# A change to a kernel

A Trainium2 kernel in raw Bass. Each change is traced through the code before it is run; then its result is given, and at the end why.

## The inputs

From the reference program:

~~~python
kernel_name = 'mk_prb_d1_jaxref_r8_b4c78d'
_drawn_inputs = setup_inputs
def setup_inputs(seed: int=0):
    np.random.seed(seed)
    _w = jnp.asarray
    def _L0_attn_setup():
        import jax, jax.numpy as jnp
        import numpy as np
        B, S, HID = (2, 256, 512)
        H, P, N, G, K = (128, 64, 128, 8, 4)
        INTER = H * P
        CONV_DIM = INTER + 2 * G * N
        CHUNK = 128
        EPS = 1e-05
        DT_MIN, DT_MAX = (0.0, 100.0)
        def _segsum(a):
            c = a.shape[-1]
            s = jnp.cumsum(a, axis=-1)
            diff = s[..., :, None] - s[..., None, :]
            mask = jnp.tril(jnp.ones((c, c), dtype=bool))
            return jnp.where(mask, diff, -jnp.inf)
        key = jax.random.key(seed)
        ks = jax.random.split(key, 4)
        proj = INTER + CONV_DIM + H
        return {'x': jax.random.normal(ks[0], (B, S, HID), jnp.float32), 'in_proj_w': jax.random.normal(ks[1], (proj, HID), jnp.float32) * 0.02, 'conv_w': jax.random.normal(ks[2], (CONV_DIM, 1, K), jnp.float32) * 0.2, 'conv_b': jnp.zeros((CONV_DIM,), jnp.float32), 'dt_bias': jnp.ones((H,), jnp.float32), 'A_log': jnp.log(jnp.arange(1, H + 1, dtype=jnp.float32)), 'D': jnp.ones((H,), jnp.float32), 'norm_w': jnp.ones((INTER,), jnp.float32), 'out_proj_w': jax.random.normal(ks[3], (HID, INTER), jnp.float32) * 0.02}
    _L0_attn_in = _L0_attn_setup()
    def _L0_ffn_setup():
        import jax, jax.numpy as jnp
        import numpy as np
        R = 16
        ALPHA = 32
        SCALING = ALPHA / R
        E = 8
        TOP_K = 2
        key = jax.random.key(seed)
        ks = jax.random.split(key, 5)
        B, S, D = (4, 256, 512)
        x = jax.random.normal(ks[0], (B, S, D), dtype=jnp.float32)
        base_W = jax.random.normal(ks[1], (D, D), dtype=jnp.float32) * 0.02
        router_W = jax.random.normal(ks[2], (E, D), dtype=jnp.float32) * 0.02
        lora_A = jax.random.normal(ks[3], (E, D, R), dtype=jnp.float32) * 0.02
        lora_B = jax.random.normal(ks[4], (E, R, D), dtype=jnp.float32) * 0.02
        return {'x': x, 'base_W': base_W, 'router_W': router_W, 'lora_A': lora_A, 'lora_B': lora_B}
    _L0_ffn_in = _L0_ffn_setup()
    _d = {'L0_attn_x': _L0_attn_in['x'], 'L0_attn_in_proj_w': _L0_attn_in['in_proj_w'], 'L0_attn_conv_w': _L0_attn_in['conv_w'], 'L0_attn_conv_b': _L0_attn_in['conv_b'], 'L0_attn_dt_bias': _L0_attn_in['dt_bias'], 'L0_attn_A_log': _L0_attn_in['A_log'], 'L0_attn_D': _L0_attn_in['D'], 'L0_attn_norm_w': _L0_attn_in['norm_w'], 'L0_attn_out_proj_w': _L0_attn_in['out_proj_w'], 'L0_ffn_base_W': _L0_ffn_in['base_W'], 'L0_ffn_router_W': _L0_ffn_in['router_W'], 'L0_ffn_lora_A': _L0_ffn_in['lora_A'], 'L0_ffn_lora_B': _L0_ffn_in['lora_B']}
    _x0 = _d['L0_attn_x']
    _d['L0_attn_x'] = jax.random.normal(jax.random.fold_in(jax.random.key(seed), 1), (1, 1024, 512), dtype=_x0.dtype)
    del _x0
    return _d
def setup_inputs(seed=0):
    import zlib
    import numpy as np
    out = dict(_drawn_inputs(seed))
    spreads = {'L0_attn_conv_b': (0.0, 0.1),
     'L0_attn_dt_bias': (1.0, 0.6),
     'L0_attn_D': (1.0, 0.2),
     'L0_attn_norm_w': (1.0, 0.2)}
    factors = {'L0_attn_A_log': 8.0, 'L0_ffn_router_W': 2.736}
    for name, (base, spread) in spreads.items():
        noise = np.random.default_rng([zlib.crc32(name.encode()), seed]).standard_normal(out[name].shape)
        drawn = base * np.exp(spread * noise) if base else spread * noise
        out[name] = jnp.asarray(drawn.astype(out[name].dtype))
    for name, factor in factors.items():
        out[name] = (out[name] * factor).astype(out[name].dtype)
    return out
~~~

## The kernel

This version passes the check below. Parts that the changes do not touch are left out, as marked.

~~~python
import numpy as np
import concourse.bass as bass
from concourse import mybir
from contextlib import ExitStack
def mamba_moe_block_kernel(nc, x, wa, wg, wo, wdt, cw, cbias, nw, dtb, alog, dvec, wbase, wrt, wla, wlb,
                           ident_c, tri_c, ex_c, out):
    f32, f32r, bf16, u32 = (mybir.dt.float32, mybir.dt.float32r, mybir.dt.bfloat16, mybir.dt.uint32)
    ALU, ACT, AX = mybir.AluOpType, mybir.ActivationFunctionType, mybir.AxisListType
    T, NS, NC, NB = 1024, 16, 8, 8
    M = NS * NC
    EPS = 1e-5
    acc_d = nc.dram_tensor("acc_d", [NC, 128, 512], f32, kind="Internal").ap()
    part_d = nc.dram_tensor("part_d", [NC, 128, 512], f32, kind="Internal").ap()
    acr_d = nc.dram_tensor("acr_d", [NS, NC, 8, 128], f32, kind="Internal").ap()
    sct_d = nc.dram_tensor("sct_d", [NC, 128, NS, 4, 8], f32, kind="Internal").ap()
    eal_d = nc.dram_tensor("eal_d", [NS, 8, NC], f32, kind="Internal").ap()
    tiles = [("dt",), ("la",)]
    for s in range(NS):
        if s % 2 == 0:
            tiles += [("B", s), ("C", s)]
        tiles += [("H", s, j) for j in range(4)]
    def chan(t):
        if t[0] == "H":
            return 4 * t[1] + t[2]
        return (64 if t[0] == "B" else 72) + t[1] // 2
    def wtile(t):
        return wdt if t[0] == "dt" else wla if t[0] == "la" else wa[chan(t)]
    ctiles = tiles[2:]
    tile_no = {t: i for i, t in enumerate(ctiles)}
    slot_halves = {m: [] for m in range(M + 1)}
    for s in range(1, NS):
        ks = [2 * i + u for i, t in enumerate(ctiles) if t[1] == s for u in range(2)]
        for c, n in enumerate((2, 1, 1, 2, 2, 1, 1, 2) if s % 2 == 0 else (1,) * 8):
            slot_halves[8 * (s - 1) + c], ks = ks[:n], ks[n:]
    jobs = [("X", i, (i,)) for i in range(8)] + [("DT", 0, (4,)), ("DT", 1, (5,)), ("LG", 0, (6,)), ("LG", 1, (7,))]
    jobs += [("LA", 0, (4,)), ("LGt", 0, (5,)), ("LA", 1, (6,)), ("A", 0, (0, 1)), ("WT", 0, (7,)), ("WT", 1, (4,))]
    jobs += [("WX", 0, (5,)), ("WX", 1, (6,))] + [("F", i, (4 + i % 4,)) for i in range(4)] + [("A", 1, (2, 3))]
# ... lines 38 to 40 left out
    def in_turn(kind, i):
        turn[0] += 1
        return (kind, i, (5 + turn[0] % 3,))
# ... lines 44 to 60 left out
    before = {}
    in_bank = {}
    for kind, i, banks in jobs:
        before[kind, i] = {in_bank[b] for b in banks if b in in_bank}
        in_bank.update({b: (kind, i) for b in banks})
    def n7(m):
        return 7 * (m // 8) + m % 8 + 1
    def n0(m):
        return 7 * (m // 8) + m % 8
    def ngc(m):
        return 8 * (m // 16) + m % 8 + 1
    def nsa(m):
        return 6 * (m // 8) + m % 8
    ctx = ExitStack()
    with ctx:
        def sb(name, shape, dt=f32):
            return ctx.enter_context(nc.sbuf_tensor(name, shape, dt))
        def sem(name):
            return ctx.enter_context(nc.semaphore(name))
# ... lines 80 to 83 left out
        Cx = sb("Cx", [128, T])
        CH = sb("CH", [128, T], f32r)
        CL = sb("CL", [128, T], f32r)
        GH = sb("GH", [128, 4, 512], f32r)
        GL = sb("GL", [128, 4, 512], f32r)
        OH = sb("OH", [128, 4, 512], f32r)
        OL = sb("OL", [128, 4, 512], f32r)
        TS = sb("TS", [128, 4, 512])
        AR = [sb(f"AR{i}", [128, 4, 128]) for i in range(2)]
        AH = [sb(f"AH{i}", [128, 4, 128], f32r) for i in range(2)]
        AL = [sb(f"AL{i}", [128, 4, 128], f32r) for i in range(2)]
        Gt = sb("Gt", [128, NC, 128])
        BH = sb("BH", [128, NC, 128], f32r)
        BL = sb("BL", [128, NC, 128], f32r)
        SC = [sb(f"SC{i}", [128, NC, 4, 8]) for i in range(2)]
        EA = [sb(f"EA{i}", [128, 8, NC]) for i in range(2)]
        AB = [sb(f"AB{i}", [128, 8, 128]) for i in range(2)]
        EM = [sb(f"EM{i}", [128, 1024]) for i in range(2)]
        xch = [sb(f"xch{i}", [128, 512]) for i in range(2)]
        dxh = sb("dxh", [128, 512])
        DH = sb("DH", [128, 512], f32r)
        DL = sb("DL", [128, 512], f32r)
        dhs = [sb(f"dhs{i}", [128, 512]) for i in range(2)]
        yb = sb("yb", [128, 512])
        sq = sb("sq", [128, 512], bf16)
        gTh = sb("gTh", [128, 4, 128], f32r)
        gTl = sb("gTl", [128, 4, 128], f32r)
        S = sb("S", [128, 512])
        SH = sb("SH", [128, 512], f32r)
        SL = sb("SL", [128, 512], f32r)
        Sa = sb("Sa", [128, 512])
        pl = [sb(f"pl{i}", [128, 512]) for i in range(2)]
        al = [sb(f"al{i}", [128, 512]) for i in range(2)]
        ident = sb("ident", [128, 128])
        tri = sb("tri", [128, 128])
        Dbc = sb("Dbc", [128, 128])
        cwt = sb("cwt", [128, 80, 4])
        cbt = sb("cbt", [128, 80])
# ... lines 122 to 124 left out
        sqs = sb("sqs", [128, 2, NC])
        rst = sb("rst", [128, NC, 2])
        mhalf = sb("mhalf", [128, 1])
# ... lines 128 to 133 left out
        nmr = sb("nmr", [128, NC])
        ealt = sb("ealt", [128, NC])
        io8 = sb("io8", [128, 8])
        sm = sb("sm", [128, NC, 5])
        P = ctx.enter_context(nc.psum_tensor("P", [128, NB, 512], f32))
        Q = [hsX[1][:, j, :] for j in range(4)] + [EM[0][:, :]]
        midT, lgT, Qe = (hsX[0][:, j, :] for j in (1, 2, 3))
        lb = S
        pre = Gt[:, :, :].rearrange("p c l -> p (c l)")
        ones, exw = pre[:, 0:128], pre[:, 128:256]
        lg, pr, mx8, ixf = (pre[:, 256 + 64 * i:320 + 64 * i].rearrange("p (t e) -> p t e", t=NC) for i in range(4))
        ix8 = pre[:, 512:576].bitcast(u32).rearrange("p (t e) -> p t e", t=NC)
        wd = pre[:, 576:768].rearrange("p (b t e) -> p b t e", b=3, t=NC)
        E = P[:, 2:4, :].rearrange("p b (h l) -> p (b h) l", h=4)
        x_in = [sem(f"x_in{i}") for i in range(NC)]
        cst_in, prm_in, ts_in, acr_st, eal_st = (
# ... lines 150 to 155 left out
        pl_in = [sem(f"pl_in{i}") for i in range(2)]
# ... lines 157 to 165 left out
            sem(n) for n in ("mx_", "ix_", "wd_", "wtp", "wdT_", "wxp", "mt", "dtv", "ac", "dec"))
        s_eac, s_ealt, s_edec, s_wdec, s_f, s_acc0, s_scp, s_scc = (
            sem(n) for n in ("eac", "ealt_", "edec", "wdec", "fp", "acc0", "scp", "scc"))
        s_a, s_tap, s_conv, s_x = (sem(n) for n in ("ap_", "tap", "conv", "xs_"))
        s_t, s_gap, s_exp, s_bg, s_gb, s_bh, s_ch, s_bl, s_cl = (
            sem(n) for n in ("tp_", "gap", "exp", "bgp", "gb", "bh_", "ch_", "bl_", "cl_"))
        s_xch, s_dxh, s_dh, s_dl, s_dhs, s_sa, s_m, s_sl, s_sh = (
            sem(n) for n in ("xch_", "dxh_", "dh_", "dl_", "dhs_", "sa_", "m_", "sl_", "sh_"))
        s_gt, s_sg, s_gtr, s_gth, s_gtl, s_sq, s_v, s_rst = (
            sem(n) for n in ("gtp", "sg_", "gtr", "gth", "gtl", "sq_", "v_", "rst_"))
        s_stp, s_st, s_off, s_t1, s_tp, s_y, s_t2, s_g, s_o, s_pl, s_plb, s_al, s_oh, s_ol = (
            sem(n) for n in ("stp", "st_", "offp", "t1", "tpl", "yp", "t2", "g_", "op", "pl_", "plb", "al_", "oh_", "ol_"))
        te, se, ve, pe_, sp = nc.tensor, nc.scalar, nc.vector, nc.gpsimd, nc.sync
        freed = {
            "X": lambda i: [(s_xl, i + 1)], "DT": lambda u: [(s_z, u + 1)], "LG": lambda u: [(s_lgt, u + 1)],
            "LA": lambda u: [(s_mid, u + 1)], "LGt": lambda i: [(s_lg, 1)], "A": lambda i: [(s_conv, 3 * i + 3)],
            "WT": lambda u: [(s_wdt, u + 1)], "WX": lambda u: [(s_mt, u + 1)], "F": lambda i: [(s_acc0, i + 1)],
            "SC": lambda c: [(s_scc, c + 1)],
            "T": lambda m: [(s_dhs, m + 1)],
            "BG": lambda m: [(s_gb, ngc(m))], "GT": lambda m: [(s_g, m + 1)],
            "GTr": lambda m: [(s_gtl, m + 1)], "O": lambda m: [(s_plb if m // 8 % 2 else s_pl, ngc(m))],
            "St": lambda m: [(s_st, n7(m))], "Off": lambda m: [(s_t1, n0(m))], "Y": lambda m: [(s_t2, m + 1)],
        }
        def bank(kind, i):
            return P[:, at[kind, i][0], :]
        def pair(kind, i):
            b0 = at[kind, i][0]
            return P[:, b0:b0 + 2, :].rearrange("p b n -> p (b n)")
        def banks_free(kind, i):
            for what, n in sorted(before[kind, i]):
                for event, count in freed[what](n):
                    te.wait_ge(event, count)
        def as_f(t):
            return t.bitcast(f32)
        def mm3(o, ops, first=True, last=True):
            n = len(ops)
            for i, (ah_, al_, bh_, bl_) in enumerate(ops):
                te.matmul(o, ah_, bh_, start=(first and i == 0), stop=False)
                te.matmul(o, ah_, bl_, start=False, stop=False)
                r = te.matmul(o, al_, bh_, start=False, stop=(last and i == n - 1))
            return r
        def half(u):
            return slice(u * 512, (u + 1) * 512)
        def tok(c):
            return slice(c * 128, (c + 1) * 128)
        xs = [pl[0], pl[1], al[0], al[1], Sa, dhs[0], dxh, yb]
        sct_b = (xch[0], xch[1], EM[1][:, 0:512], EM[1][:, 512:1024], S, pl[0], pl[1], al[0])
        def tile_out(i):
            t = ctiles[i]
            return Bx[:, :] if t[0] == "B" else Cx[:, :] if t[0] == "C" else hsX[t[1] % 2][:, t[2], :]
        def XN(ti):
            return hsX[1][:, ti // 2, (ti % 2) * 512:(ti % 2) * 512 + 512]
        def bc(v):
            return v.unsqueeze(2).broadcast_to([128, 8, 64])
        def h8(t):
            return t.rearrange("p (h d) -> p h d", h=8)
# ... lines 222 to 244 left out
        def pe_gate(m):
            s, c = divmod(m, 8)
            banks_free("GT", m)
            o = bank("GT", m)
            for k in range(4):
                te.wait_ge(s_gl, 4 * (1 + s) + k + 1)
                r = mm3(o, [(xh[:, k, tok(c)], xl[:, k, tok(c)], GH[:, k, :], GL[:, k, :])], first=k == 0, last=k == 3)
            r.then_inc(s_gt, 1)
# ... lines 253 to 366 left out
        def act_ring(i):
            if i >= len(tiles):
                return
            se.wait_ge(ring_in[i % 2], 16 * (i // 2 + 1))
            if i >= 2:
                se.wait_ge(*((s_dt, 2), (s_la, 2))[i - 2] if i < 4 else (s_a, i - 3))
                se.wait_ge(ring_lo, i - 1)
            se.activation(AH[i % 2][:, :, :], AR[i % 2][:, :, :], ACT.Copy).then_inc(ring_hi, 1)
        def act_tap(i):
            n, t = chan(ctiles[i]), ctiles[i]
            se.wait_ge(s_a, i + 1)
            if t[0] == "H" and t[1] > 1:
                se.wait_ge(s_t, 8 * (t[1] - 1))
            elif t[0] != "H" and t[1] > 0:
                se.wait_ge(s_bg, 4 * t[1])
                se.wait_ge(s_ch, 4 * t[1])
                se.wait_ge(s_cl, 4 * t[1])
            se.activation(tile_out(i), pair("A", i), ACT.Identity, bias=cbt[:, n:n + 1], scale=cwt[:, n, 3:4]).then_inc(s_tap, 1)
        def act_silu(i):
            se.wait_ge(s_conv, 3 * i + 3)
            se.activation(tile_out(i), tile_out(i), ACT.Silu).then_inc(s_x, 1)
        def act_gate_hi(s):
            se.wait_ge(ts_in, 16 * (2 + 2 * s))
            for k in range(4):
                se.activation(GH[:, k, :], TS[:, k, :], ACT.Copy).then_inc(s_gh, 1)
        def act_front(m):
            s, c = divmod(m, 8)
            if s % 2 == 0:
                se.wait_ge(s_bg, ngc(m))
                if s and c != 7:
                    se.wait_ge(s_stp, n7(m - 8))
                if s and c:
                    se.wait_ge(s_off, n0(m - 8))
                se.activation(BH[:, c, :], bank("BG", m)[:, 0:128], ACT.Copy).then_inc(s_bh, 1)
                se.activation(CH[:, tok(c)], Cx[:, tok(c)], ACT.Copy).then_inc(s_ch, 1)
            se.wait_ge(rows_in[m % 2], 16 * (m // 2 + 1))
            se.wait_ge(sc_in[s % 2], 32 * (s // 2 + 1))
            if m:
                se.wait_ge(s_m, m)
            else:
                se.wait_ge(s_conv, 18)
            for h in range(8):
                r = se.activation(E[:, h, :], AB[m % 2][:, h, :], ACT.Relu, bias=SC[s % 2][:, c, 3, h:h + 1], scale=-1.0)
            r.then_inc(s_gap, 1)
            se.wait_ge(s_gap, m + 1)
            se.activation(E[:, :, :], E[:, :, :], ACT.Exp, scale=-1.0).then_inc(s_exp, 1)
        def act_state_hi(m):
            if m % 8:
                se.wait_ge(s_st, n0(m))
                if n0(m) > 1:
                    se.wait_ge(s_off, n0(m) - 1)
                    se.wait_ge(s_sl, n0(m) - 1)
                se.activation(SH[:, :], S[:, :], ACT.Copy).then_inc(s_sh, 1)
            if m % 8 != 7:
                se.wait_ge(s_dxh, n7(m))
                if m > 0:
                    se.wait_ge(s_stp, n7(m) - 1)
                    se.wait_ge(s_dl, n7(m) - 1)
                se.activation(DH[:, :], dxh[:, :], ACT.Copy).then_inc(s_dh, 1)
        def act_program():
            def normalise(b0):
                se.wait_ge(s_nmr, b0 // 4 + 1)
                for ti in (b0 + 1, b0 + 3):
                    se.activation(XN(ti), xs[ti][:, :], ACT.Identity, bias=nmr[:, ti:ti + 1],
                                  scale=rs0[:, ti, 1:2]).then_inc(s_xna, 1)
            def turn_x(ti):
                se.wait_ge(s_xt, ti + 1)
                se.activation(xh[:, :, tok(ti)], bank("X", ti).rearrange("p (k t) -> p k t", k=4), ACT.Copy).then_inc(s_xh, 1)
# ... lines 435 to 445 left out
                turn_x(ti)
            se.wait_ge(prm_in, PRM)
            se.activation(wrh[:, :, :], wrr[:, :, :], ACT.Copy).then_inc(s_wrh, 1)
            for u in range(2):
                se.wait_ge(s_dt, u + 1)
                se.activation(Q[0][:, half(u)], bank("DT", u), ACT.Identity, bias=par[:, 0:1]).then_inc(s_z, 1)
            se.activation(An[:, :], par[:, 1:2], ACT.Exp).then_inc(s_an, 1)
            se.wait_ge(s_nz, 1)
# ... lines 454 to 470 left out
            for u in range(2):
                se.wait_ge(s_wtp, u + 1)
                if u == 0:
                    se.wait_ge(s_lgtr, 1)
                se.activation(lgT[0:8, half(u)], bank("WT", u)[0:8, :], ACT.Copy).then_inc(s_wdt, 1)
            act_ring(4)
            act_silu(0)
            se.wait_ge(s_ac, NC)
            se.activation(Q[2], Q[1], ACT.Exp).then_inc(s_eac, 1)
            se.activation(ealt[:, :], Q[1].rearrange("p (c l) -> p c l", c=NC)[:, :, 127], ACT.Exp).then_inc(s_ealt, 1)
            se.wait_ge(s_dec, NC)
            se.wait_ge(s_wxp, 2)
            se.activation(Qe, Q[3], ACT.Exp).then_inc(s_edec, 1)
            act_tap(1)
            act_ring(5)
            act_silu(1)
            act_tap(2)
            act_ring(6)
            se.wait_ge(s_acc0, NC)
            for c in range(NC):
# ... lines 491 to 495 left out
                se.activation(sct_b[c][:, 0:512].rearrange("p (s v h) -> p v s h", s=NS, v=4),
                              bank("SC", c).rearrange("p (v s h) -> p v s h", v=4, s=NS), ACT.Copy).then_inc(s_scc, 1)
            se.wait_ge(s_f, NC)
            act_gate_hi(0)
            for i in range(3, 6):
                act_tap(i)
                act_ring(i + 4)
                act_silu(i - 1)
            act_silu(5)
            se.wait_ge(acc_st[5], 16)
            act_front(0)
            act_state_hi(0)
            se.wait_ge(s_gt, 1)
            se.activation(bank("GT", 0), bank("GT", 0), ACT.Silu).then_inc(s_sg, 1)
            for i in range(NC):
                se.wait_ge(sct_st[i], 16)
            for m in range(M + 1):
# ... lines 513 to 525 left out
                if m < M:
# ... lines 527 to 529 left out
                    if m:
                        se.wait_ge(s_sq, m)
                    se.activation(sq[:, :], yb[:, :], ACT.Square, accum_out=sqs[:, s % 2, c:c + 1]).then_inc(s_sq, 1)
                if m and ps % 2 == 0:
                    se.wait_ge(s_o, m)
                    if pm >= 2:
                        se.wait_ge(acc_st[(pm - 2) % 8], 16 * ((pm - 2) // 8 + 2))
                    se.activation(pl[pc % 2][:, :], bank("O", pm), ACT.Copy).then_inc(s_pl, 1)
                if m < M:
                    se.wait_ge(s_gtr, m + 1)
                    if m:
                        se.wait_ge(s_o, m)
                    se.activation(gTh[:, :, :], bank("GTr", m).rearrange("p (k t) -> p k t", k=4), ACT.Copy).then_inc(s_gth, 1)
                    if c == 0:
                        se.wait_ge(ts_in, 16 * (3 + 2 * s))
                        for j in range(4):
                            se.activation(OH[:, j, :], TS[:, j, :], ACT.Copy, scale=nwt[:, 4 * s + j:4 * s + j + 1]).then_inc(s_oh, 1)
                    for i in done:
                        act_ring(i + 4)
                        act_silu(i)
                if m + 1 < M:
                    se.wait_ge(s_gt, m + 2)
                    se.activation(bank("GT", m + 1), bank("GT", m + 1), ACT.Silu).then_inc(s_sg, 1)
        def dve_conv(i):
            n = chan(ctiles[i])
            raw, o = pair("A", i), tile_out(i)
            ve.wait_ge(s_tap, i + 1)
            for d in range(1, 4):
                if d > 1:
                    ve.wait_ge(s_conv, 3 * i + d - 1)
                ve.scalar_tensor_tensor(out=o[:, d:T], in0=raw[:, 0:T - d], scalar=cwt[:, n, 3 - d:4 - d],
                                        in1=o[:, d:T], op0=ALU.mult, op1=ALU.add).then_inc(s_conv, 1)
        def dve_front(m):
            s, c = divmod(m, 8)
            o = bank("T", m)
            ve.wait_ge(s_t, m + 1)
            ve.wait_ge(sc_in[s % 2], 32 * (s // 2 + 1))
            if m > 1:
                ve.wait_ge(s_y, m - 1)
            ve.tensor_tensor(h8(xch[m % 2][:, :]), h8(o), bc(SC[s % 2][:, c, 0, :]), ALU.mult).then_inc(s_xch, 1)
            if c != 7:
                if m:
                    ve.wait_ge(s_dl, n7(m) - 1)
                ve.tensor_tensor(h8(dxh[:, :]), h8(o), bc(SC[s % 2][:, c, 2, :]), ALU.mult).then_inc(s_dxh, 1)
            if m > 1:
                ve.wait_ge(s_tp, n0(m - 2))
                ve.wait_ge(s_t2, m - 1)
            ve.tensor_tensor(h8(dhs[m % 2][:, :]), h8(o), bc(Dbc[:, 8 * s:8 * s + 8]), ALU.mult).then_inc(s_dhs, 1)
            if s % 2 == 0:
                o = bank("BG", m)
                ve.wait_ge(s_bh, ngc(m))
                if s and c != 7:
                    ve.wait_ge(s_stp, n7(m - 8))
                ve.tensor_tensor(BL[:, c, :], o[:, 0:128], as_f(BH[:, c, :]), ALU.subtract).then_inc(s_bl, 1)
                if s:
                    ve.wait_ge(s_m, m - 7)
                ve.tensor_tensor(Gt[:, c, :], o[:, 128:256], tri[:, :], ALU.mult).then_inc(s_gb, 1)
        def dve_decay(m):
            s, c = divmod(m, 8)
            ve.wait_ge(s_gb, ngc(m) if s % 2 == 0 else 4 * (s + 1))
            ve.wait_ge(s_exp, m + 1)
            if m > 1:
                ve.wait_ge(s_y, m - 1)
            ve.tensor_tensor(EM[m % 2][:, :].rearrange("p (h l) -> p h l", h=8), E[:, :, :],
                             Gt[:, c, :].unsqueeze(1).broadcast_to([128, 8, 128]), ALU.mult).then_inc(s_m, 1)
        def dve_program():
            n_link = [0]
            def link(ins):
                n_link[0] += 1
                ins.then_inc(s_link, 1)
                ve.wait_ge(s_link, n_link[0])
            def stats(ti):
                ve.wait_ge(x_in[ti], 16)
                ve.bn_stats(bnst[:, ti, :], xs[ti][:, :]).then_inc(s_bst, 1)
            def rstd(b0):
                b1 = slice(b0, b0 + 4)
                ve.wait_ge(s_bst, b0 + 4)
                for ti in range(b0, b0 + 4):
                    ve.bn_aggr(mv[:, ti, :], bnst[:, ti, :]).then_inc(s_mv, 1)
                ve.wait_ge(s_mv, b0 + 4)
                ve.tensor_scalar(rs0[:, b1, 0], mv[:, b1, 1], EPS, None, ALU.add).then_inc(s_var, 1)
# ... lines 611 to 676 left out
            def acc0(ti):
                ve.wait_ge(s_f, ti + 1)
                ve.tensor_tensor(xs[ti][:, :], bank("F", ti), xs[ti][:, :], ALU.add).then_inc(s_acc0, 1)
# ... lines 680 to 693 left out
            for c in range(NC):
                ve.tensor_scalar(Q[3][:, tok(c)], Q[1][:, tok(c)], -1.0, Q[1][:, c * 128 + 127:c * 128 + 128],
                                 ALU.mult, ALU.add).then_inc(s_dec, 1)
            ve.wait_ge(s_edec, 1)
            ve.tensor_tensor(Qe, Qe, Q[0], ALU.mult).then_inc(s_wdec, 1)
            dve_conv(1)
            for ti in range(4, NC):
                acc0(ti)
            for i in range(2, 6):
                dve_conv(i)
            for i in range(NC):
                ve.wait_ge(sct_st[i], 16)
                ve.wait_ge(acc_st[i], 16)
            dve_front(0)
            dve_decay(0)
            for m in range(M + 1):
                s, c = divmod(m, 8)
                pm, pc, ps = m - 1, (m - 1) % 8, (m - 1) // 8
                if m + 1 < M:
                    dve_front(m + 1)
                if m < M:
                    o = bank("St", m) if c != 7 else None
                    if c:
                        ve.wait_ge(s_off, n0(m))
                        ve.wait_ge(s_gtr, m)
                        ve.wait_ge(s_sq, m)
                        ve.tensor_tensor(h8(yb[:, :]), h8(bank("Off", m)), bc(SC[s % 2][:, c, 1, :]), ALU.mult).then_inc(s_t1, 1)
                    if c == 0:
                        ve.wait_ge(s_stp, n7(m))
                        if m:
                            ve.wait_ge(s_sl, n7(m) - 1)
                        ve.tensor_copy(S[:, :], o).then_inc(s_st, 1)
                    elif c != 7:
                        ve.wait_ge(s_stp, n7(m))
                        ve.wait_ge(s_sa, nsa(m))
                        ve.wait_ge(s_sl, n0(m))
                        ve.tensor_tensor(S[:, :], o, Sa[:, :], ALU.add).then_inc(s_st, 1)
                if m + 1 < M:
                    dve_decay(m + 1)
                if m < M:
                    ve.wait_ge(s_y, m + 1)
                    if c:
                        ve.wait_ge(s_tp, n0(m))
                    else:
                        ve.wait_ge(s_dhs, m + 1)
                        if m:
                            ve.wait_ge(s_gtr, m)
                            ve.wait_ge(s_sq, m)
                    ve.tensor_tensor(yb[:, :], bank("Y", m), (yb if c else dhs[m % 2])[:, :], ALU.add).then_inc(s_t2, 1)
                    ve.wait_ge(s_t2, m + 1)
                    ve.wait_ge(s_sg, m + 1)
                    ve.tensor_tensor(yb[:, :], bank("GT", m), yb[:, :], ALU.mult).then_inc(s_g, 1)
                    for k in slot_halves[m + 1]:
                        if k % 2:
                            dve_conv(k // 2)
                if m and ps % 2:
                    n_ = ngc(pm)
                    ve.wait_ge(s_o, m)
                    ve.wait_ge(pl_in[pc % 2], 16 * ((n_ + 1) // 2))
                    ve.wait_ge(al_in[pc % 2], 16 * ((n_ + 1) // 2))
                    ve.wait_ge(s_rst, n_)
                    ve.tensor_tensor(pl[pc % 2][:, :], bank("O", pm), pl[pc % 2][:, :], ALU.add).then_inc(s_plb, 1)
                    ve.wait_ge(s_plb, n_)
                    ve.scalar_tensor_tensor(out=al[pc % 2][:, :], in0=pl[pc % 2][:, :], scalar=rst[:, pc, 1:2],
                                            in1=al[pc % 2][:, :], op0=ALU.mult, op1=ALU.add).then_inc(s_al, 1)
                if m < M:
                    ve.wait_ge(s_gth, m + 1)
                    ve.tensor_tensor(gTl[:, :, :], bank("GTr", m).rearrange("p (k t) -> p k t", k=4),
                                     as_f(gTh[:, :, :]), ALU.subtract).then_inc(s_gtl, 1)
                    if c == 0:
                        for j in range(4):
                            ve.wait_ge(s_oh, 4 * s + j + 1)
                            ve.scalar_tensor_tensor(out=OL[:, j, :], in0=TS[:, j, :], scalar=nwt[:, 4 * s + j:4 * s + j + 1],
                                                    in1=as_f(OH[:, j, :]), op0=ALU.mult, op1=ALU.subtract).then_inc(s_ol, 1)
        def pool_ring(i):
            if i >= len(tiles):
                return
            pe_.wait_ge(ring_hi, i + 1)
            pe_.tensor_tensor(AL[i % 2][:, :, :], AR[i % 2][:, :, :], as_f(AH[i % 2][:, :, :]), ALU.subtract).then_inc(ring_lo, 1)
        def pool_gate_lo(n):
            for k in range(4):
                pe_.wait_ge(s_gh, 4 * n + k + 1)
                pe_.tensor_tensor(GL[:, k, :], TS[:, k, :], as_f(GH[:, k, :]), ALU.subtract).then_inc(s_gl, 1)
        def pool_front(m):
            s, c = divmod(m, 8)
            if c:
                pe_.wait_ge(s_sh, n0(m))
                pe_.tensor_tensor(SL[:, :], S[:, :], as_f(SH[:, :]), ALU.subtract).then_inc(s_sl, 1)
            if c != 7:
                pe_.wait_ge(s_dh, n7(m))
                pe_.tensor_tensor(DL[:, :], dxh[:, :], as_f(DH[:, :]), ALU.subtract).then_inc(s_dl, 1)
            if 0 < c < 7:
                pe_.wait_ge(sc_in[s % 2], 32 * (s // 2 + 1))
                pe_.tensor_tensor(h8(Sa[:, :]), h8(S[:, :]), bc(EA[s % 2][:, :, c]), ALU.mult).then_inc(s_sa, 1)
            if s % 2 == 0:
                pe_.wait_ge(s_ch, ngc(m))
                pe_.tensor_tensor(CL[:, tok(c)], Cx[:, tok(c)], as_f(CH[:, tok(c)]), ALU.subtract).then_inc(s_cl, 1)
        def pool_program():
            pe_.iota(io8[:, :], [[1, 8]], base=0, channel_multiplier=0, allow_small_or_imprecise_dtypes=True).then_inc(s_iota, 1)
            pe_.wait_ge(s_mh, 1)
            for b0 in (0, 4):
                b1 = slice(b0, b0 + 4)
                pe_.wait_ge(s_var, b0 // 4 + 1)
                pe_.tensor_tensor(rs0[:, b1, 1], rs0[:, b1, 0], mhalf[:, 0:1].broadcast_to([128, 4]), ALU.pow).then_inc(s_rs, 1)
            for i in range(3):
                pool_ring(i)
            pool_gate_lo(0)
            for i in range(3, 7):
                pool_ring(i)
            pool_gate_lo(1)
            for i in range(7, 10):
                pool_ring(i)
            pe_.wait_ge(prm_in, PRM)
            for i in range(NC):
                pe_.wait_ge(sct_st[i], 16)
                pe_.wait_ge(acc_st[i], 16)
            pool_front(0)
            for m in range(M):
                s, c = divmod(m, 8)
                if c:
                    pe_.wait_ge(s_t1, n0(m))
                    pe_.wait_ge(s_dhs, m + 1)
                    pe_.tensor_tensor(yb[:, :], yb[:, :], dhs[m % 2][:, :], ALU.add).then_inc(s_tp, 1)
                if c == 7 and s + 1 < NS:
                    pool_gate_lo(2 + s)
                if m + 1 < M:
                    pool_front(m + 1)
                if s % 2:
                    n_ = ngc(m)
                    pe_.wait_ge(s_sq, m + 1)
                    if n_ > 8:
                        pe_.wait_ge(s_al, n_ - 8)
                    pe_.tensor_tensor(rst[:, c, 0:1], sqs[:, 0, c:c + 1], sqs[:, 1, c:c + 1], ALU.add).then_inc(s_v, 1)
                    pe_.wait_ge(s_v, 2 * n_ - 1)
                    pe_.tensor_scalar(rst[:, c, 0:1], rst[:, c, 0:1], 1.0 / 1024, EPS, ALU.mult, ALU.add).then_inc(s_v, 1)
                    pe_.wait_ge(s_v, 2 * n_)
                    pe_.tensor_tensor(rst[:, c, 1:2], rst[:, c, 0:1], mhalf[:, :], ALU.pow).then_inc(s_rst, 1)
                for k in slot_halves[m + 1]:
                    if k % 2:
                        pool_ring(k // 2 + 4)
        def sp_ring(i):
            if i >= len(tiles):
                return
            if i >= 2:
                sp.wait_ge(ring_lo, i - 1)
            sp.dma_start(AR[i % 2][:, :, :], wtile(tiles[i])).then_inc(ring_in[i % 2], 16)
        def sp_rows(m):
            s, c = divmod(m, 8)
            if m >= 2:
                sp.wait_ge(s_gap, m - 1)
            sp.dma_start(AB[m % 2][:, :, :], acr_d[s, c:c + 1].broadcast_to([128, 8, 128])).then_inc(rows_in[m % 2], 16)
# ... lines 845 to 930 left out
        PRM = 16 * len(prm)
# ... lines 932 to 936 left out
def kernel(**inputs):
# ... lines 938 to 944 left out
    def kt(a):
        n = a.shape[0]
        return _np.ascontiguousarray(a.reshape(n, 4, 128).transpose(2, 1, 0))
# ... lines 948 to 968 left out
    args = [nc.dram_tensor("in_" + n, a.shape, _mybir.dt.from_np(a.dtype), kind="ExternalInput").ap()
            for n, a in arrays.items()]
    out = nc.dram_tensor("out_0", (1024, 512), _mybir.dt.float32, kind="ExternalOutput").ap()
# ... lines 972 to 975 left out
~~~

## The check

Each version is built for the chip and then run in the instruction-level simulator with its race detector on. The run must end, and the outputs must be finite and agree with the reference within bounds. A version can fail by a data race, a semaphore race, a deadlock, NaN or inf, wrong values, a read of memory that it has not written, or a refusal by the build. The simulator fills memory that was never written with NaN and refuses most reads of bytes that still belong to an earlier tile.

## Change 1, to the kernel above

~~~diff
--- before.py
+++ after.py
@@ -30,8 +30,9 @@
     slot_halves = {m: [] for m in range(M + 1)}
     for s in range(1, NS):
         ks = [2 * i + u for i, t in enumerate(ctiles) if t[1] == s for u in range(2)]
-        for c, n in enumerate((2, 1, 1, 2, 2, 1, 1, 2) if s % 2 == 0 else (1,) * 8):
-            slot_halves[8 * (s - 1) + c], ks = ks[:n], ks[n:]
+        for c, n in enumerate((2, 1, 1, 2, 2, 1, 1, 2) if s % 2 == 0 else (0,) + (1,) * 6 + (2,) if s == 1 else (1,) * 8):
+            slot_halves[max(8 * (s - 1) + c - 1, 0)] += ks[:n]
+            ks = ks[n:]
     jobs = [("X", i, (i,)) for i in range(8)] + [("DT", 0, (4,)), ("DT", 1, (5,)), ("LG", 0, (6,)), ("LG", 1, (7,))]
     jobs += [("LA", 0, (4,)), ("LGt", 0, (5,)), ("LA", 1, (6,)), ("A", 0, (0, 1)), ("WT", 0, (7,)), ("WT", 1, (4,))]
     jobs += [("WX", 0, (5,)), ("WX", 1, (6,))] + [("F", i, (4 + i % 4,)) for i in range(4)] + [("A", 1, (2, 3))]
@@ -103,15 +104,17 @@
         dxh = sb("dxh", [128, 512])
         DH = sb("DH", [128, 512], f32r)
         DL = sb("DL", [128, 512], f32r)
-        dhs = [sb(f"dhs{i}", [128, 512]) for i in range(2)]
+        hsr = sb("hsr", [128, 512])
+        dhs = sb("dhs", [128, 512])
         yb = sb("yb", [128, 512])
+        th = sb("th", [128, T])
+        tg = sb("tg", [128, 512])
         sq = sb("sq", [128, 512], bf16)
         gTh = sb("gTh", [128, 4, 128], f32r)
         gTl = sb("gTl", [128, 4, 128], f32r)
         S = sb("S", [128, 512])
         SH = sb("SH", [128, 512], f32r)
         SL = sb("SL", [128, 512], f32r)
-        Sa = sb("Sa", [128, 512])
         pl = [sb(f"pl{i}", [128, 512]) for i in range(2)]
         al = [sb(f"al{i}", [128, 512]) for i in range(2)]
         ident = sb("ident", [128, 128])
@@ -134,7 +137,6 @@
         nmr = sb("nmr", [128, NC])
         ealt = sb("ealt", [128, NC])
         io8 = sb("io8", [128, 8])
-        sm = sb("sm", [128, NC, 5])
         P = ctx.enter_context(nc.psum_tensor("P", [128, NB, 512], f32))
         Q = [hsX[1][:, j, :] for j in range(4)] + [EM[0][:, :]]
         midT, lgT, Qe = (hsX[0][:, j, :] for j in (1, 2, 3))
@@ -143,6 +145,7 @@
         ones, exw = pre[:, 0:128], pre[:, 128:256]
         lg, pr, mx8, ixf = (pre[:, 256 + 64 * i:320 + 64 * i].rearrange("p (t e) -> p t e", t=NC) for i in range(4))
         ix8 = pre[:, 512:576].bitcast(u32).rearrange("p (t e) -> p t e", t=NC)
+        sm = pre[:, 768:808].rearrange("p (t v) -> p t v", t=NC)
         wd = pre[:, 576:768].rearrange("p (b t e) -> p b t e", b=3, t=NC)
         E = P[:, 2:4, :].rearrange("p b (h l) -> p (b h) l", h=4)
         x_in = [sem(f"x_in{i}") for i in range(NC)]
@@ -166,24 +169,24 @@
             sem(n) for n in ("mx_", "ix_", "wd_", "wtp", "wdT_", "wxp", "mt", "dtv", "ac", "dec"))
         s_eac, s_ealt, s_edec, s_wdec, s_f, s_acc0, s_scp, s_scc = (
             sem(n) for n in ("eac", "ealt_", "edec", "wdec", "fp", "acc0", "scp", "scc"))
-        s_a, s_tap, s_conv, s_x = (sem(n) for n in ("ap_", "tap", "conv", "xs_"))
-        s_t, s_gap, s_exp, s_bg, s_gb, s_bh, s_ch, s_bl, s_cl = (
-            sem(n) for n in ("tp_", "gap", "exp", "bgp", "gb", "bh_", "ch_", "bl_", "cl_"))
+        s_a, s_tap, s_conv, s_th, s_x, s_half = (sem(n) for n in ("ap_", "tap", "conv", "th_", "xs_", "half"))
+        s_t, s_hsr, s_gap, s_exp, s_bg, s_gb, s_bh, s_ch, s_bl, s_cl = (
+            sem(n) for n in ("tp_", "hsr_", "gap", "exp", "bgp", "gb", "bh_", "ch_", "bl_", "cl_"))
         s_xch, s_dxh, s_dh, s_dl, s_dhs, s_sa, s_m, s_sl, s_sh = (
             sem(n) for n in ("xch_", "dxh_", "dh_", "dl_", "dhs_", "sa_", "m_", "sl_", "sh_"))
-        s_gt, s_sg, s_gtr, s_gth, s_gtl, s_sq, s_v, s_rst = (
-            sem(n) for n in ("gtp", "sg_", "gtr", "gth", "gtl", "sq_", "v_", "rst_"))
-        s_stp, s_st, s_off, s_t1, s_tp, s_y, s_t2, s_g, s_o, s_pl, s_plb, s_al, s_oh, s_ol = (
-            sem(n) for n in ("stp", "st_", "offp", "t1", "tpl", "yp", "t2", "g_", "op", "pl_", "plb", "al_", "oh_", "ol_"))
+        s_gt, s_tg, s_sg, s_gtr, s_gth, s_gtl, s_sq, s_v, s_rst = (
+            sem(n) for n in ("gtp", "tg_", "sg_", "gtr", "gth", "gtl", "sq_", "v_", "rst_"))
+        s_stp, s_st, s_off, s_t1, s_tp, s_y, s_t2, s_g, s_o, s_pl, s_plr, s_alo, s_al, s_oh, s_ol = (
+            sem(n) for n in ("stp", "st_", "offp", "t1", "tpl", "yp", "t2", "g_", "op", "pl_", "plr", "alo", "al_", "oh_", "ol_"))
         te, se, ve, pe_, sp = nc.tensor, nc.scalar, nc.vector, nc.gpsimd, nc.sync
         freed = {
             "X": lambda i: [(s_xl, i + 1)], "DT": lambda u: [(s_z, u + 1)], "LG": lambda u: [(s_lgt, u + 1)],
             "LA": lambda u: [(s_mid, u + 1)], "LGt": lambda i: [(s_lg, 1)], "A": lambda i: [(s_conv, 3 * i + 3)],
             "WT": lambda u: [(s_wdt, u + 1)], "WX": lambda u: [(s_mt, u + 1)], "F": lambda i: [(s_acc0, i + 1)],
             "SC": lambda c: [(s_scc, c + 1)],
-            "T": lambda m: [(s_dhs, m + 1)],
+            "T": lambda m: [(s_xch, m + 1)] + ([(s_dxh, n7(m))] if m % 8 != 7 else []),
             "BG": lambda m: [(s_gb, ngc(m))], "GT": lambda m: [(s_g, m + 1)],
-            "GTr": lambda m: [(s_gtl, m + 1)], "O": lambda m: [(s_plb if m // 8 % 2 else s_pl, ngc(m))],
+            "GTr": lambda m: [(s_gtl, m + 1)], "O": lambda m: [(s_alo if m // 8 % 2 else s_pl, ngc(m))],
             "St": lambda m: [(s_st, n7(m))], "Off": lambda m: [(s_t1, n0(m))], "Y": lambda m: [(s_t2, m + 1)],
         }
         def bank(kind, i):
@@ -208,7 +211,7 @@
             return slice(u * 512, (u + 1) * 512)
         def tok(c):
             return slice(c * 128, (c + 1) * 128)
-        xs = [pl[0], pl[1], al[0], al[1], Sa, dhs[0], dxh, yb]
+        xs = [pl[0], pl[1], al[0], al[1], tg, hsr, dxh, yb]
         sct_b = (xch[0], xch[1], EM[1][:, 0:512], EM[1][:, 512:1024], S, pl[0], pl[1], al[0])
         def tile_out(i):
             t = ctiles[i]
@@ -375,6 +378,7 @@
         def act_tap(i):
             n, t = chan(ctiles[i]), ctiles[i]
             se.wait_ge(s_a, i + 1)
+            se.wait_ge(s_half, 2)
             if t[0] == "H" and t[1] > 1:
                 se.wait_ge(s_t, 8 * (t[1] - 1))
             elif t[0] != "H" and t[1] > 0:
@@ -382,15 +386,21 @@
                 se.wait_ge(s_ch, 4 * t[1])
                 se.wait_ge(s_cl, 4 * t[1])
             se.activation(tile_out(i), pair("A", i), ACT.Identity, bias=cbt[:, n:n + 1], scale=cwt[:, n, 3:4]).then_inc(s_tap, 1)
-        def act_silu(i):
+        def act_tanh(i):
             se.wait_ge(s_conv, 3 * i + 3)
-            se.activation(tile_out(i), tile_out(i), ACT.Silu).then_inc(s_x, 1)
+            if i:
+                se.wait_ge(s_x, i)
+            se.activation(th[:, :], tile_out(i), ACT.Tanh).then_inc(s_th, 1)
         def act_gate_hi(s):
             se.wait_ge(ts_in, 16 * (2 + 2 * s))
             for k in range(4):
                 se.activation(GH[:, k, :], TS[:, k, :], ACT.Copy).then_inc(s_gh, 1)
         def act_front(m):
             s, c = divmod(m, 8)
+            se.wait_ge(s_t, m + 1)
+            if m:
+                se.wait_ge(s_dhs, m)
+            se.activation(hsr[:, :], bank("T", m), ACT.Copy).then_inc(s_hsr, 1)
             if s % 2 == 0:
                 se.wait_ge(s_bg, ngc(m))
                 if s and c != 7:
@@ -446,6 +456,8 @@
                 turn_x(ti)
             se.wait_ge(prm_in, PRM)
             se.activation(wrh[:, :, :], wrr[:, :, :], ACT.Copy).then_inc(s_wrh, 1)
+            se.activation(cwt[:, :, :], cwt[:, :, :], ACT.Copy, scale=0.5).then_inc(s_half, 1)
+            se.activation(cbt[:, :], cbt[:, :], ACT.Copy, scale=0.5).then_inc(s_half, 1)
             for u in range(2):
                 se.wait_ge(s_dt, u + 1)
                 se.activation(Q[0][:, half(u)], bank("DT", u), ACT.Identity, bias=par[:, 0:1]).then_inc(s_z, 1)
@@ -474,7 +486,7 @@
                     se.wait_ge(s_lgtr, 1)
                 se.activation(lgT[0:8, half(u)], bank("WT", u)[0:8, :], ACT.Copy).then_inc(s_wdt, 1)
             act_ring(4)
-            act_silu(0)
+            act_tanh(0)
             se.wait_ge(s_ac, NC)
             se.activation(Q[2], Q[1], ACT.Exp).then_inc(s_eac, 1)
             se.activation(ealt[:, :], Q[1].rearrange("p (c l) -> p c l", c=NC)[:, :, 127], ACT.Exp).then_inc(s_ealt, 1)
@@ -483,7 +495,7 @@
             se.activation(Qe, Q[3], ACT.Exp).then_inc(s_edec, 1)
             act_tap(1)
             act_ring(5)
-            act_silu(1)
+            act_tanh(1)
             act_tap(2)
             act_ring(6)
             se.wait_ge(s_acc0, NC)
@@ -500,13 +512,13 @@
             for i in range(3, 6):
                 act_tap(i)
                 act_ring(i + 4)
-                act_silu(i - 1)
-            act_silu(5)
+                act_tanh(i - 1)
+            act_tanh(5)
             se.wait_ge(acc_st[5], 16)
             act_front(0)
             act_state_hi(0)
             se.wait_ge(s_gt, 1)
-            se.activation(bank("GT", 0), bank("GT", 0), ACT.Silu).then_inc(s_sg, 1)
+            se.activation(tg[:, :], bank("GT", 0), ACT.Tanh, scale=0.5).then_inc(s_tg, 1)
             for i in range(NC):
                 se.wait_ge(sct_st[i], 16)
             for m in range(M + 1):
@@ -535,6 +547,11 @@
                     if pm >= 2:
                         se.wait_ge(acc_st[(pm - 2) % 8], 16 * ((pm - 2) // 8 + 2))
                     se.activation(pl[pc % 2][:, :], bank("O", pm), ACT.Copy).then_inc(s_pl, 1)
+                if m and ps % 2:
+                    n_ = ngc(pm)
+                    se.wait_ge(pl_in[pc % 2], 16 * ((n_ + 1) // 2))
+                    se.wait_ge(s_rst, n_)
+                    se.activation(pl[pc % 2][:, :], pl[pc % 2][:, :], ACT.Copy, scale=rst[:, pc, 1:2]).then_inc(s_plr, 1)
                 if m < M:
                     se.wait_ge(s_gtr, m + 1)
                     if m:
@@ -546,10 +563,11 @@
                             se.activation(OH[:, j, :], TS[:, j, :], ACT.Copy, scale=nwt[:, 4 * s + j:4 * s + j + 1]).then_inc(s_oh, 1)
                     for i in done:
                         act_ring(i + 4)
-                        act_silu(i)
+                        act_tanh(i)
                 if m + 1 < M:
                     se.wait_ge(s_gt, m + 2)
-                    se.activation(bank("GT", m + 1), bank("GT", m + 1), ACT.Silu).then_inc(s_sg, 1)
+                    se.wait_ge(s_sg, m + 1)
+                    se.activation(tg[:, :], bank("GT", m + 1), ACT.Tanh, scale=0.5).then_inc(s_tg, 1)
         def dve_conv(i):
             n = chan(ctiles[i])
             raw, o = pair("A", i), tile_out(i)
@@ -559,10 +577,18 @@
                     ve.wait_ge(s_conv, 3 * i + d - 1)
                 ve.scalar_tensor_tensor(out=o[:, d:T], in0=raw[:, 0:T - d], scalar=cwt[:, n, 3 - d:4 - d],
                                         in1=o[:, d:T], op0=ALU.mult, op1=ALU.add).then_inc(s_conv, 1)
+        def dve_silu(i):
+            o = tile_out(i)
+            ve.wait_ge(s_th, i + 1)
+            ve.scalar_tensor_tensor(out=o, in0=th[:, :], scalar=1.0, in1=o, op0=ALU.add, op1=ALU.mult).then_inc(s_x, 1)
+        def dve_gate(m):
+            o = bank("GT", m)
+            ve.wait_ge(s_tg, m + 1)
+            ve.scalar_tensor_tensor(out=o, in0=tg[:, :], scalar=1.0, in1=o, op0=ALU.add, op1=ALU.mult).then_inc(s_sg, 1)
         def dve_front(m):
             s, c = divmod(m, 8)
             o = bank("T", m)
-            ve.wait_ge(s_t, m + 1)
+            ve.wait_ge(s_hsr, m + 1)
             ve.wait_ge(sc_in[s % 2], 32 * (s // 2 + 1))
             if m > 1:
                 ve.wait_ge(s_y, m - 1)
@@ -571,10 +597,6 @@
                 if m:
                     ve.wait_ge(s_dl, n7(m) - 1)
                 ve.tensor_tensor(h8(dxh[:, :]), h8(o), bc(SC[s % 2][:, c, 2, :]), ALU.mult).then_inc(s_dxh, 1)
-            if m > 1:
-                ve.wait_ge(s_tp, n0(m - 2))
-                ve.wait_ge(s_t2, m - 1)
-            ve.tensor_tensor(h8(dhs[m % 2][:, :]), h8(o), bc(Dbc[:, 8 * s:8 * s + 8]), ALU.mult).then_inc(s_dhs, 1)
             if s % 2 == 0:
                 o = bank("BG", m)
                 ve.wait_ge(s_bh, ngc(m))
@@ -696,11 +718,14 @@
                                  ALU.mult, ALU.add).then_inc(s_dec, 1)
             ve.wait_ge(s_edec, 1)
             ve.tensor_tensor(Qe, Qe, Q[0], ALU.mult).then_inc(s_wdec, 1)
+            dve_silu(0)
             dve_conv(1)
             for ti in range(4, NC):
                 acc0(ti)
+            dve_silu(1)
             for i in range(2, 6):
                 dve_conv(i)
+                dve_silu(i)
             for i in range(NC):
                 ve.wait_ge(sct_st[i], 16)
                 ve.wait_ge(acc_st[i], 16)
@@ -712,6 +737,7 @@
                 if m + 1 < M:
                     dve_front(m + 1)
                 if m < M:
+                    dve_gate(m)
                     o = bank("St", m) if c != 7 else None
                     if c:
                         ve.wait_ge(s_off, n0(m))
@@ -727,7 +753,11 @@
                         ve.wait_ge(s_stp, n7(m))
                         ve.wait_ge(s_sa, nsa(m))
                         ve.wait_ge(s_sl, n0(m))
-                        ve.tensor_tensor(S[:, :], o, Sa[:, :], ALU.add).then_inc(s_st, 1)
+                        ve.tensor_tensor(S[:, :], o, S[:, :], ALU.add).then_inc(s_st, 1)
+                if m < M:
+                    for k in slot_halves[m]:
+                        if k % 2:
+                            dve_silu(k // 2)
                 if m + 1 < M:
                     dve_decay(m + 1)
                 if m < M:
@@ -739,7 +769,7 @@
                         if m:
                             ve.wait_ge(s_gtr, m)
                             ve.wait_ge(s_sq, m)
-                    ve.tensor_tensor(yb[:, :], bank("Y", m), (yb if c else dhs[m % 2])[:, :], ALU.add).then_inc(s_t2, 1)
+                    ve.tensor_tensor(yb[:, :], bank("Y", m), (yb if c else dhs)[:, :], ALU.add).then_inc(s_t2, 1)
                     ve.wait_ge(s_t2, m + 1)
                     ve.wait_ge(s_sg, m + 1)
                     ve.tensor_tensor(yb[:, :], bank("GT", m), yb[:, :], ALU.mult).then_inc(s_g, 1)
@@ -749,13 +779,10 @@
                 if m and ps % 2:
                     n_ = ngc(pm)
                     ve.wait_ge(s_o, m)
-                    ve.wait_ge(pl_in[pc % 2], 16 * ((n_ + 1) // 2))
                     ve.wait_ge(al_in[pc % 2], 16 * ((n_ + 1) // 2))
                     ve.wait_ge(s_rst, n_)
-                    ve.tensor_tensor(pl[pc % 2][:, :], bank("O", pm), pl[pc % 2][:, :], ALU.add).then_inc(s_plb, 1)
-                    ve.wait_ge(s_plb, n_)
-                    ve.scalar_tensor_tensor(out=al[pc % 2][:, :], in0=pl[pc % 2][:, :], scalar=rst[:, pc, 1:2],
-                                            in1=al[pc % 2][:, :], op0=ALU.mult, op1=ALU.add).then_inc(s_al, 1)
+                    ve.scalar_tensor_tensor(out=al[pc % 2][:, :], in0=bank("O", pm), scalar=rst[:, pc, 1:2],
+                                            in1=al[pc % 2][:, :], op0=ALU.mult, op1=ALU.add).then_inc(s_alo, 1)
                 if m < M:
                     ve.wait_ge(s_gth, m + 1)
                     ve.tensor_tensor(gTl[:, :, :], bank("GTr", m).rearrange("p (k t) -> p k t", k=4),
@@ -776,6 +803,9 @@
                 pe_.tensor_tensor(GL[:, k, :], TS[:, k, :], as_f(GH[:, k, :]), ALU.subtract).then_inc(s_gl, 1)
         def pool_front(m):
             s, c = divmod(m, 8)
+            if s % 2 == 0:
+                pe_.wait_ge(s_ch, ngc(m))
+                pe_.tensor_tensor(CL[:, tok(c)], Cx[:, tok(c)], as_f(CH[:, tok(c)]), ALU.subtract).then_inc(s_cl, 1)
             if c:
                 pe_.wait_ge(s_sh, n0(m))
                 pe_.tensor_tensor(SL[:, :], S[:, :], as_f(SH[:, :]), ALU.subtract).then_inc(s_sl, 1)
@@ -784,10 +814,11 @@
                 pe_.tensor_tensor(DL[:, :], dxh[:, :], as_f(DH[:, :]), ALU.subtract).then_inc(s_dl, 1)
             if 0 < c < 7:
                 pe_.wait_ge(sc_in[s % 2], 32 * (s // 2 + 1))
-                pe_.tensor_tensor(h8(Sa[:, :]), h8(S[:, :]), bc(EA[s % 2][:, :, c]), ALU.mult).then_inc(s_sa, 1)
-            if s % 2 == 0:
-                pe_.wait_ge(s_ch, ngc(m))
-                pe_.tensor_tensor(CL[:, tok(c)], Cx[:, tok(c)], as_f(CH[:, tok(c)]), ALU.subtract).then_inc(s_cl, 1)
+                pe_.tensor_tensor(h8(S[:, :]), h8(S[:, :]), bc(EA[s % 2][:, :, c]), ALU.mult).then_inc(s_sa, 1)
+            pe_.wait_ge(s_hsr, m + 1)
+            if m:
+                pe_.wait_ge(s_t2, m)
+            pe_.tensor_tensor(h8(dhs[:, :]), h8(hsr[:, :]), bc(Dbc[:, 8 * s:8 * s + 8]), ALU.mult).then_inc(s_dhs, 1)
         def pool_program():
             pe_.iota(io8[:, :], [[1, 8]], base=0, channel_multiplier=0, allow_small_or_imprecise_dtypes=True).then_inc(s_iota, 1)
             pe_.wait_ge(s_mh, 1)
@@ -808,29 +839,36 @@
                 pe_.wait_ge(sct_st[i], 16)
                 pe_.wait_ge(acc_st[i], 16)
             pool_front(0)
-            for m in range(M):
+            for m in range(M + 1):
                 s, c = divmod(m, 8)
-                if c:
-                    pe_.wait_ge(s_t1, n0(m))
-                    pe_.wait_ge(s_dhs, m + 1)
-                    pe_.tensor_tensor(yb[:, :], yb[:, :], dhs[m % 2][:, :], ALU.add).then_inc(s_tp, 1)
-                if c == 7 and s + 1 < NS:
-                    pool_gate_lo(2 + s)
-                if m + 1 < M:
-                    pool_front(m + 1)
-                if s % 2:
-                    n_ = ngc(m)
-                    pe_.wait_ge(s_sq, m + 1)
-                    if n_ > 8:
-                        pe_.wait_ge(s_al, n_ - 8)
-                    pe_.tensor_tensor(rst[:, c, 0:1], sqs[:, 0, c:c + 1], sqs[:, 1, c:c + 1], ALU.add).then_inc(s_v, 1)
-                    pe_.wait_ge(s_v, 2 * n_ - 1)
-                    pe_.tensor_scalar(rst[:, c, 0:1], rst[:, c, 0:1], 1.0 / 1024, EPS, ALU.mult, ALU.add).then_inc(s_v, 1)
-                    pe_.wait_ge(s_v, 2 * n_)
-                    pe_.tensor_tensor(rst[:, c, 1:2], rst[:, c, 0:1], mhalf[:, :], ALU.pow).then_inc(s_rst, 1)
-                for k in slot_halves[m + 1]:
-                    if k % 2:
-                        pool_ring(k // 2 + 4)
+                if m < M:
+                    if c:
+                        pe_.wait_ge(s_t1, n0(m))
+                        pe_.wait_ge(s_dhs, m + 1)
+                        pe_.tensor_tensor(yb[:, :], yb[:, :], dhs[:, :], ALU.add).then_inc(s_tp, 1)
+                    if c == 7 and s + 1 < NS:
+                        pool_gate_lo(2 + s)
+                    if m + 1 < M:
+                        pool_front(m + 1)
+                    if s % 2:
+                        n_ = ngc(m)
+                        pe_.wait_ge(s_sq, m + 1)
+                        if n_ > 8:
+                            pe_.wait_ge(s_alo, n_ - 8)
+                            pe_.wait_ge(s_plr, n_ - 8)
+                        pe_.tensor_tensor(rst[:, c, 0:1], sqs[:, 0, c:c + 1], sqs[:, 1, c:c + 1], ALU.add).then_inc(s_v, 1)
+                        pe_.wait_ge(s_v, 2 * n_ - 1)
+                        pe_.tensor_scalar(rst[:, c, 0:1], rst[:, c, 0:1], 1.0 / 1024, 4 * EPS, ALU.mult, ALU.add).then_inc(s_v, 1)
+                        pe_.wait_ge(s_v, 2 * n_)
+                        pe_.tensor_tensor(rst[:, c, 1:2], rst[:, c, 0:1], mhalf[:, :], ALU.pow).then_inc(s_rst, 1)
+                    for k in slot_halves[m + 1]:
+                        if k % 2:
+                            pool_ring(k // 2 + 4)
+                if m and (m - 1) // 8 % 2:
+                    n_, r = ngc(m - 1), (m - 1) % 2
+                    pe_.wait_ge(s_alo, n_)
+                    pe_.wait_ge(s_plr, n_)
+                    pe_.tensor_tensor(al[r][:, :], al[r][:, :], pl[r][:, :], ALU.add).then_inc(s_al, 1)
         def sp_ring(i):
             if i >= len(tiles):
                 return
~~~

### Trace

1. Diff, in order.
- `slot_halves`: schedule moved one slot earlier; s=1 gets (0,1,1,1,1,1,1,2).
- Buffers: `dhs` single, `hsr`, `th`, `tg` new, `Sa` gone, `sm` becomes `pre[:, 768:808]`.
- Semaphores: `s_th`, `s_half`, `s_hsr`, `s_tg`, `s_plr`, `s_alo` new, `s_plb` gone; `freed` for T and O changed.
- `xs[4]`, `xs[5]` become `tg`, `hsr`.
- ACT: tap waits `s_half`; tanh into `th`; `hsr` copy; `cwt`, `cbt` halved; tanh into `tg`; `pl` scaled in place.
- DVE: `dve_silu`, `dve_gate`; `dhs` product gone; `S` added in place; `al` takes bank O directly.
- Pool: CL first, `S` scaled in place, `dhs` product, 4*EPS, loop to M, final `al += pl`.

2. Slots. s=1 holds ks 12..19 (tiles 6..9): slots 0..5 take one each, slot 6 takes 18 and 19. s=2 holds ks 20..31: slot 7 {20,21}, 8 {22}, 9 {23}, 10 {24,25}, 11 {26,27}, 12, 13 one each, 14 {30,31}. s=3: slots 15..22. s=15 ends at slot 118. The sums are 8, 12, 8, so no half is lost, and no slot has two odd halves.

3. Values. `cwt` and `cbt` are halved, so the tile holds v/2; `th` = tanh(v/2); `(th + 1.0) * o` = silu(v). The gate is not halved: tanh(0.5g) and (1+t)·g give 2·silu(g). Thus `yb` is doubled, the mean of squares is four times as large, and `4 * EPS` matches; rst halves both parts back. Even parts in `pl` are also doubled and get the same rst. The arithmetic agrees.

4. Can a conv read unhalved weights? ACT waits `s_half` 2 in `act_tap`, and the DVE taps wait `s_tap, i + 1`. Both halvings are therefore finished. They follow `se.wait_ge(prm_in, PRM)`; the parameter list is left out.

5. `th` is single. tanh(i) waits `s_x, i`, the DVE read of tile i-1; `dve_silu(i)` waits `s_th, i + 1`. Prologue: `dve_silu(0)` precedes `dve_conv(1)`, and ACT's tanh(0) precedes tap(1). tanh(1) needs conv(1) and s_x 1, both reachable. Then conv(2), silu(2): tanh(2) sits behind tap(3), whose bank asks at most for an earlier conv. Trips 3 to 5 repeat this.

6. Steady: tile 6 has k=13 in slot 1, so conv in DVE trip 0, tanh at ACT's trip 0 tail, silu in DVE trip 1 through `slot_halves[m]`. Tile 9 has conv in trip 5 and silu in trip 6, before T(8) is needed by `act_front(8)`. The last, tile 79, converts in trip 117.

7. Does the earlier B tile hang? Tile 10 (B, s=2), slot 7, belongs to trip 6; its tap waits s_bg, s_ch, s_cl ≥ 8. s_ch 8 comes from `act_front(7)`, s_cl 8 from the start of `pool_front(7)` in Pool trip 6. With CL moved ahead of the s_sh wait, Pool needs only tp(6) first, which needs t1(6), which needs gate(6), whose tanh is at ACT's trip 5 tail. Nothing printed loops back to the tap. Whether the tap follows `act_front(7)` on ACT is in left-out lines.

8. `hsr` and bank T. ACT reads T after `s_t`, increments s_hsr; DVE waits `s_hsr, m + 1` before reading the same bank, so the two never overlap. PE's reuse needs s_xch m+1, and s_dxh n7(m) when c≠7; both imply the ACT read. Next `hsr` write waits `s_dhs, m`, Pool's read. `hsr` as xs[5] waits `acc_st[5]`.

9. `tg` as xs[4]: ACT has no wait on acc_st[4] before its first tanh. However, `act_state_hi(0)` waits `s_dxh` 1, and DVE issues that product only after `ve.wait_ge(acc_st[i], 16)` for all eight. The store of tg is over by then. Later writes wait `s_sg, m + 1`, DVE's read of the preceding chunk.

10. GT bank: ACT's read, then `s_tg`, then DVE's in-place write, then `s_sg` before the product; PE waits s_g. These are ordered in that sequence.

11. Single `dhs`. Pool writes chunk m after `s_t2, m`; where chunk m-1 has c≠0, DVE's t2 of it waited s_tp, so this covers Pool's own tp(m-1), and the t2 of c=0 is the DVE reader. tp(m) waits s_dhs m+1, and t2 at c=0 waits it too. For m+1=1, Pool waits s_t2 1, which needs Y(0), not Pool's trip 1. Removed DVE waits on s_tp n0(m-2) and s_t2 m-1 guarded only the old double buffer.

12. `S` in place. Pool's SL reads S, then the product reads the same elements of S and overwrites them in place. ACT's read into SH is covered by `s_sh, n0(m)`. DVE's add waits s_sa 6s+c and s_sl; for m=9 that is 7 and 8. At c=0 it waits s_sl 7s, after the last product at c=6. ACT reads the sum after s_st.

13. `pl` and `al`. ACT scales pl after pl_in and s_rst; DVE updates al with s_alo; Pool waits both at `ngc(m - 1)` and raises s_al. For chunk 8, n_=1, Pool trip 9; for 127, n_=64, trip 128, which the longer loop supplies. rst is rewritten only after s_alo and s_plr n_-8. Even copies into pl wait acc_st of pm-2, expected to follow s_al; SP's lines are left out. Bank O is freed by s_alo, its only odd reader.

14. Can Pool's tail block? Trip m waits s_alo(m-1), in DVE trip m after g(m), which needs tp(m), earlier in the same Pool trip. s_plr(m-1) needs rst(m-1) from Pool trip m-1. The ring wait meets ACT's tail of trip m, which needs GTr(m), hence g(m). No cycle in the printed lines.

15. Legality: Pool touches only SBUF; DVE's new three-operand forms take at most one PSUM tensor and write fp32. `sm` takes columns 768..807, beyond `wd` (576..767), and Gt's column 768 is first overwritten by chunk 6's mask.

16. Space: change is +2048 hsr, -2048 dhs, +4096 th, +2048 tg, -2048 Sa, -160 sm = +3936 B. Printed buffers, with hsX, Bx, xh, xl inferred as 69632 B, come to about 211748 B against about 208 KiB (about 212,800 B). That leaves about 1,100 B for small tiles whose lines are left out (nwt, wrr, wrh, bnst and the like). The total cannot be formed, so this stays open, tight but plausible.

17. Weighing: no certain fault in the printed lines. The riskiest new access is ACT's first write of `tg` over the stored xs[4], closed by the `s_dxh` wait behind DVE's `acc_st` loop. Remaining doubt is the space total and the tap's place in ACT's left-out lines. The forecast is a pass.

Verdict before the run: it passes the check (chance of passing: 80 in 100).

### Result

The version passed the check. It also gave the right result on a Trainium2 chip.

## Why change 1 passed

A near version deadlocked:

~~~text
DeadlockException: Deadlock detected!
simulate(): machine quiescent with 11 timeline(s) still parked — deadlock:
  Core 0: ACT waits for PL, PL waits for ACT.
  Core 0: ACT is stuck at I-13035 (Activation, kernel.py:388): cl_ (Sem207) is 7 and must be >= 8. PL I-23698 (TensorTensor, kernel.py:821) would add 1, but comes 3 instructions after I-23693, where PL is stuck; 56 more instructions would add to it.
  Core 0: PL is stuck at I-23693 (TensorTensor, kernel.py:808): sh_ (Sem216) is 6 and must be >= 7. ACT I-13039 (Activation, kernel.py:429) would add 1, but comes 2 instructions after I-13035, where ACT is stuck; 105 more instructions would add to it.
[cut]
~~~

From that version to this one:

~~~diff
--- before.py
+++ after.py
@@ -804,4 +804,7 @@
         def pool_front(m):
             s, c = divmod(m, 8)
+            if s % 2 == 0:
+                pe_.wait_ge(s_ch, ngc(m))
+                pe_.tensor_tensor(CL[:, tok(c)], Cx[:, tok(c)], as_f(CH[:, tok(c)]), ALU.subtract).then_inc(s_cl, 1)
             if c:
                 pe_.wait_ge(s_sh, n0(m))
@@ -817,7 +820,4 @@
                 pe_.wait_ge(s_t2, m)
             pe_.tensor_tensor(h8(dhs[:, :]), h8(hsr[:, :]), bc(Dbc[:, 8 * s:8 * s + 8]), ALU.mult).then_inc(s_dhs, 1)
-            if s % 2 == 0:
-                pe_.wait_ge(s_ch, ngc(m))
-                pe_.tensor_tensor(CL[:, tok(c)], Cx[:, tok(c)], as_f(CH[:, tok(c)]), ALU.subtract).then_inc(s_cl, 1)
         def pool_program():
             pe_.iota(io8[:, :], [[1, 8]], base=0, channel_multiplier=0, allow_small_or_imprecise_dtypes=True).then_inc(s_iota, 1)
~~~

The tightest place is the tap of the first B tile of `s = 2`. In `act_tap`, `se.wait_ge(s_cl, 4 * t[1])` asks for 8, and the eighth increment comes from `pool_front(7)`. This change moves the tile to slot 7, so its tap is likely in trip 6, ahead of `act_state_hi(7)` on ACT.

In the near version Pool ran the `CL` subtract last in `pool_front`. The message shows ACT stuck with `cl_` at 7, needing 8, and PL stuck with `sh_` at 6, needing 7. Seven is `n0(7)`, the wait `pe_.wait_ge(s_sh, n0(m))` before `SL`. The missing `sh_` increment is ACT's I-13039, behind I-13035; the missing `cl_` increment is PL's I-23698, behind I-23693. Each queue is in order, so neither moves.

Here `pe_.wait_ge(s_ch, ngc(m))` and the `CL` subtract stand first in `pool_front`. They need only `s_ch` 8, from `act_front(7)`. `act_tap` waits `s_ch` before `s_cl`, and ACT was stuck on `cl_`, so `s_ch` was already 8: `act_front(7)` precedes the tap. The deciding rule comes from code and message: what an in-order queue waits for must not stand behind an instruction needing that queue's later increment.

The trace in hindsight. The forecast was right. Step 7 decided it: it found `s_cl` 8 in `pool_front(7)` and noted "CL moved ahead of the s_sh wait", the very order that separates this version from the near one. The counts recomputed agree, among them slots 7 and 118, `s_sa` 7 with `s_sl` 8 for chunk 9, +3936 B and 211748 B. Step 7 left open whether the tap follows `act_front(7)`; the message supports that it does. Step 16 rested on inferred sizes and could not form the space total; the build settles that the kernel fits. Step 13 relied on left-out SP lines for `acc_st`; the pass found no race there.

To carry over. When work on one in-order queue is moved a slot earlier, take each semaphore it waits for, find the producing instruction, and check that nothing ahead of it on its own queue waits for a later instruction of the first queue.
